# A change to a kernel

A Trainium2 kernel in raw Bass. Each change is traced through the code before it is run; then its result is given, and at the end why.

## The reference

~~~python
import numpy as np
import jax
import jax.numpy as jnp
def _softmax(x, axis=-1):
    return jax.nn.softmax(x, axis=axis)
def _gelu(x):
    return jax.nn.gelu(x, approximate=True)
def _silu(x):
    return jax.nn.silu(x)
def _sigmoid(x):
    return jax.nn.sigmoid(x)
def _layernorm(x, axis=-1, eps=1e-05):
    m = jnp.mean(x, axis=axis, keepdims=True)
    v = jnp.var(x, axis=axis, keepdims=True)
    return (x - m) / jnp.sqrt(v + eps)
def _scatter_add(tgt, idx, src, axis=0):
    return tgt.at[idx].add(src)
def _segment_sum(src, seg, n):
    return jax.ops.segment_sum(src, seg, n)
kernel_name = 'mk_gnn_resnorm_d2_gnn_r32_aef2bf'
def setup_inputs(seed: int=0):
    np.random.seed(seed)
    _w = jnp.asarray
    def _rec_inputs():
        import jax
        import jax.numpy as jnp
        _gk = jax.random.key(seed)
        x = -7.329e-05 + 0.9999 * jax.random.normal(jax.random.fold_in(_gk, 1), (50000, 256), jnp.float32)
        src = jax.random.randint(jax.random.fold_in(_gk, 2), (25000,), 0, 50000, jnp.int32)
        dst = jnp.minimum((50000 * jax.random.uniform(jax.random.fold_in(_gk, 3), (25000,)) ** 2.0).astype(jnp.int32), 49999)
        _o = jnp.argsort(dst, stable=True)
        src = src[_o]
        dst = dst[_o]
        edge_attr_64 = -9.77346e-05 + 0.999888 * jax.random.normal(jax.random.fold_in(_gk, 12), (25000, 64), jnp.float32)
        return (x, src, dst, edge_attr_64)
    x, src, dst, edge_attr_64 = _rec_inputs()
    def _L0_gnn_setup():
        import jax, jax.numpy as jnp
        import numpy as np
        DIM = 256
        HIDDEN = 256
        NUM_ENT = 6250
        NUM_TRI = 6250
        NUM_EDGES = 18750
        key = jax.random.key(seed)
        k1, k2, k3, k4, k5 = jax.random.split(key, 5)
        entity_emb = jax.random.normal(k1, (NUM_ENT, DIM), dtype=jnp.float32)
        src_idx = jax.random.randint(k2, (NUM_EDGES,), 0, NUM_ENT, dtype=jnp.int64)
        dst_idx = jax.random.randint(k3, (NUM_EDGES,), 0, NUM_TRI, dtype=jnp.int64)
        entity_triangle_index = jnp.stack([src_idx, dst_idx], axis=0)
        bound = 1.0 / np.sqrt(DIM)
        W = jax.random.uniform(k4, (HIDDEN, DIM), minval=-bound, maxval=bound, dtype=jnp.float32)
        b = jax.random.uniform(k5, (HIDDEN,), minval=-bound, maxval=bound, dtype=jnp.float32)
        return {'entity_emb': entity_emb, 'entity_triangle_index': entity_triangle_index, 'num_triangles': NUM_TRI, 'W': W, 'b': b}
    _L0_gnn_all = _L0_gnn_setup()
    _L0_gnn_in = {k: v for k, v in _L0_gnn_all.items() if k in ('W', 'b')}
    del _L0_gnn_all
    def _L1_gnn_setup():
        import jax, jax.numpy as jnp
        import numpy as np
        ALPHA = 0.2
        key = jax.random.key(seed)
        ks = jax.random.split(key, 6)
        N, E, F_IN, F_OUT, E_DIM = (50000, 25000, 256, 256, 64)
        h = jax.random.normal(ks[0], (N, F_IN), dtype=jnp.float32)
        e_feat = jax.random.normal(ks[1], (E, E_DIM), dtype=jnp.float32)
        W = jax.random.normal(ks[2], (F_OUT, F_IN), dtype=jnp.float32) * (1.0 / np.sqrt(F_IN))
        A = jax.random.normal(ks[3], (1, 2 * F_OUT + E_DIM), dtype=jnp.float32) * 0.05
        src = jax.random.randint(ks[4], (E,), 0, N, dtype=jnp.int32)
        dst = jax.random.randint(ks[5], (E,), 0, N, dtype=jnp.int32)
        return {'h': h, 'e_feat': e_feat, 'W': W, 'A': A, 'src': src, 'dst': dst}
    _L1_gnn_all = _L1_gnn_setup()
    _L1_gnn_in = {k: v for k, v in _L1_gnn_all.items() if k in ('W', 'A')}
    del _L1_gnn_all
    return {'x': x, 'src': src, 'dst': dst, 'edge_attr_64': edge_attr_64, 'L0_gnn_W': _L0_gnn_in['W'], 'L0_gnn_b': _L0_gnn_in['b'], 'L1_gnn_W': _L1_gnn_in['W'], 'L1_gnn_A': _L1_gnn_in['A']}
def reference(x, src, dst, edge_attr_64, L0_gnn_W, L0_gnn_b, L1_gnn_W, L1_gnn_A):
    import jax
    import jax.numpy as jnp
    def _L0_gnn_ref(entity_emb, entity_triangle_index, num_triangles, W, b):
        import jax, jax.numpy as jnp
        import numpy as np
        DIM = 256
        HIDDEN = 256
        NUM_ENT = 6250
        NUM_TRI = 6250
        NUM_EDGES = 18750
        src_idx = entity_triangle_index[0]
        dst_idx = entity_triangle_index[1]
        msgs = entity_emb[src_idx]
        agg = jax.ops.segment_sum(msgs, dst_idx, num_segments=num_triangles)
        counts = jax.ops.segment_sum(jnp.ones((src_idx.shape[0],), dtype=entity_emb.dtype), dst_idx, num_segments=num_triangles)
        agg = jnp.where(counts[:, None] > 0, agg / jnp.maximum(counts, 1.0)[:, None], agg)
        tri_out = jax.nn.relu(agg @ W.T + b)
        return tri_out
    def _L1_gnn_ref(h, e_feat, W, A, src, dst):
        import jax, jax.numpy as jnp
        import numpy as np
        ALPHA = 0.2
        N = h.shape[0]
        F_OUT = W.shape[0]
        z = h @ W.T
        z_src = z[src]
        z_dst = z[dst]
        a_src, a_dst, a_e = (A[0, :F_OUT], A[0, F_OUT:2 * F_OUT], A[0, 2 * F_OUT:])
        logits = z_src @ a_src + z_dst @ a_dst + e_feat @ a_e
        e = jax.nn.leaky_relu(logits, ALPHA)
        m = jax.ops.segment_max(e, dst, num_segments=N)
        ex = jnp.exp(e - m[dst])
        denom = jax.ops.segment_sum(ex, dst, num_segments=N)
        alpha = ex / denom[dst]
        h_out = jax.ops.segment_sum(alpha[:, None] * z_src, dst, num_segments=N)
        return h_out
    edge_index = jnp.stack([src, dst])
    x = _layernorm(x + _L0_gnn_ref(x, edge_index, 50000, L0_gnn_W, L0_gnn_b), axis=-1)
    x = _layernorm(x + _L1_gnn_ref(x, edge_attr_64, L1_gnn_W, L1_gnn_A, src, dst), axis=-1)
    return x
_drawn_inputs = setup_inputs
def setup_inputs(seed=0):
    import zlib
    import numpy as np
    out = dict(_drawn_inputs(seed))
    spreads = {}
    factors = {'L0_gnn_b': 2.703}
    for name, (base, spread) in spreads.items():
        noise = np.random.default_rng([zlib.crc32(name.encode()), seed]).standard_normal(out[name].shape)
        drawn = base * np.exp(spread * noise) if base else spread * noise
        out[name] = jnp.asarray(drawn.astype(out[name].dtype))
    for name, factor in factors.items():
        out[name] = (out[name] * factor).astype(out[name].dtype)
    return out
~~~

## The kernel

This version passes the check below. Parts that the changes do not touch are left out, as marked.

~~~python
from contextlib import ExitStack
import numpy as np
import concourse.bass as bass
from concourse import mybir
F32 = mybir.dt.float32
BF16 = mybir.dt.bfloat16
I32 = mybir.dt.int32
ALU = mybir.AluOpType
ACT = mybir.ActivationFunctionType
P = 128
N, D, E, DE = 50000, 256, 25000, 64
HALVES = D // P
GT = 7
TILES = 196
GROUPS = TILES // GT
GE = GT * P
EPAD = TILES * P
HT = TILES // 2
RB = 14
HB = RB // 2
BLOCK = P * RB
LAST_BLOCK = N - BLOCK
EPS = 1e-5
ALPHA = 0.2
BIG = 1e37
PAD_DST = 65535
FAR = 65536
CODE = P + 1
assert BLOCK * (GROUPS - 1) < N <= BLOCK * GROUPS and GROUPS % 2 == 0 and TILES == GROUPS * GT
DMA = 16
def gnn_kernel(nc, x, src_line, src_lane, dst_framed, dst_lane, dst_next_lane, code_step, attr_lane,
               w0_t, w1_t, w1, b0, att, out):
    table = nc.dram_tensor("row_table", (N + EPAD, D), F32).ap()
    by_edge = nc.dram_tensor("rows_by_edge", (GROUPS, P, GT * D), F32).ap()
    lead_line = nc.dram_tensor("lead_line", (EPAD,), F32).ap()
# ... lines 36 to 39 left out
    src_ordered = nc.dram_tensor("src_ordered", (EPAD, 1), I32).ap()
    dst_ordered = nc.dram_tensor("dst_ordered", (P + EPAD + 1,), I32).ap()
    dst_by_rank = nc.dram_tensor("dst_by_rank", (EPAD, 1), I32).ap()
    attr_ordered = nc.dram_tensor("attr_ordered", (EPAD, DE), F32).ap()
# ... lines 44 to 48 left out
    def block_of(blocks, whole, g, half):
        if isinstance(g, int) and g == GROUPS - 1:
            return whole[LAST_BLOCK:N, :].rearrange("(p r) d -> p (r d)", r=RB)[:, half * HB * D:(half + 1) * HB * D]
        return blocks[g][:, half * HB * D:(half + 1) * HB * D]
    def is_group(g):
        return not isinstance(g, int) or 0 <= g < GROUPS
    def wait(engine, semaphore, count):
        if not isinstance(count, int) or count > 0:
            engine.wait_ge(semaphore, count)
    def every_group(engine, turn, apart=2):
        for g in (0, 1):
            turn(g, g, 0)
        with engine.Fori(1, (GROUPS - apart) // 2) as i:
            for s in range(2):
                turn(2 * i + s, s, i)
        for g in range(GROUPS - apart, GROUPS):
            turn(g, g % 2, g // 2)
    ctx = ExitStack()
    with ctx:
        def sb(name, shape, dt=F32):
            return ctx.enter_context(nc.sbuf_tensor(name, shape, dt))
        def ps(name, shape, dt=F32):
            return ctx.enter_context(nc.psum_tensor(name, shape, dt))
        def sem(name):
            return ctx.enter_context(nc.semaphore(name))
        def pair(name):
            return [sem(f"{name}{s}") for s in range(2)]
# ... lines 76 to 129 left out
        XB = RB * D
        arena = sb("arena", [P, 6 * XB])
        x_in = arena[:, 0:2 * XB].rearrange("p (s r d) -> p s r d", s=2, r=RB)
        x_one = arena[:, 2 * XB:4 * XB].rearrange("p (s r d) -> p s r d", s=2, r=RB)
        x_two = arena[:, 4 * XB:6 * XB].rearrange("p (s r d) -> p s r d", s=2, r=RB)
        n_stats = sb("n_stats", [P, RB, 6])
        n_twice = sb("n_twice", [P, RB])
        n_gap = sb("n_gap", [P, RB])
        n_sq = sb("n_sq", [P, RB])
        n_part = sb("n_part", [P, RB])
        n_var = sb("n_var", [P, 2, RB])
        n_inv = sb("n_inv", [P, 2, RB])
        n_rstd = sb("n_rstd", [P, 2, RB])
        n_bias = sb("n_bias", [P, 2, RB])
        taken = [0]
        def view(parts, *shape):
            n = int(np.prod(shape))
            a = arena[0:parts, taken[0]:taken[0] + n]
            taken[0] += n
            if len(shape) == 2:
                a = a.rearrange("p (a b) -> p a b", a=shape[0])
            return a
        def rows(parts=HT):
            return view(parts, 2, P)
        a_dst, a_prev, a_next, a_up, a_up_next = (rows().bitcast(I32) for _ in range(5))
        ban_f, ban_r, nolead_f, nolead_r = rows(), rows(), rows(), rows()
        r_a, r_b, r_c, r_d, r_e, r_f = (rows() for _ in range(6))
        zeros_r, ones_r = rows(), rows()
        r_int, r_int2 = rows().bitcast(I32), rows().bitcast(I32)
        code_sb = view(HT, 2, 2)
        whole = view(1, 4, TILES)
        chain_row = view(1, TILES + 2)
        l_a, l_b = view(P, TILES), view(P, TILES)
        l_next, l_src = (view(P, TILES).bitcast(I32) for _ in range(2))
        w1_nat = view(P, HALVES, D)
        w1_sb = view(P, HALVES, D)
        dst_float = view(P, TILES)
        attr_sb = view(P, 2, GT * DE)
        att_wide = view(P, 4, P)
        finished = view(P, 2 * GT, D)
        LINE = HT * P
        half_line = arena[:, 0:LINE]
        half_out = arena[:, LINE:LINE + LINE // 2].bitcast(BF16)
        rank_f = arena[:, LINE + LINE // 2:LINE + LINE // 2 + 3 * TILES].rearrange("p (c t) -> p c t", c=3)
        rank_i = arena[:, LINE + LINE // 2 + 3 * TILES:LINE + LINE // 2 + 4 * TILES].bitcast(I32)
        attr_tile = dst_rows_sb[:, 0, 0, 0:DE]
        before_lane = dst_rows_sb[:, 0, 1, 0:P]
        ps_t = ps("ps_t", [P, 2, 512])
        ps_y = ps("ps_y", [P, 2, 512])
        ps_d = ps("ps_d", [P, 3, 512])
        ps_m = ps("ps_m", [P, 512])
        loaded = sem("loaded")
        consts_ready = sem("consts_ready")
        dve_step = sem("dve_step")
        wide_ready = sem("wide_ready")
        u_ready = sem("u_ready")
        tails_ready = sem("tails_ready")
        tails_row = sem("tails_row")
        chain_ready = sem("chain_ready")
        chain_cols = sem("chain_cols")
        flip_ready = sem("flip_ready")
        flipped = sem("flipped")
        exp_ready = sem("exp_ready")
        exp_done = sem("exp_done")
        disorder_counted = sem("disorder_counted")
        disorder_ready = sem("disorder_ready")
        half_loaded = sem("half_loaded")
        half_ranked = sem("half_ranked")
        rank_step = sem("rank_step")
        before_ready = sem("before_ready")
        ranked = sem("ranked")
        attr_tile_loaded = sem("attr_tile_loaded")
        pair_staged = sem("pair_staged")
        moved = sem("moved")
        framed = sem("framed")
        leads_ready = sem("leads_ready")
        leads_stored = sem("leads_stored")
        reloaded = sem("reloaded")
        setup_done = sem("setup_done")
        src_staged = sem("src_staged")
        gathers_open = sem("gathers_open")
        moves_open = sem("moves_open")
        x_loaded = pair("x_loaded")
        one_stored = pair("one_stored")
        two_stored = pair("two_stored")
        x_shifted, n_stat, n_aggr, n_vars = sem("x_shifted"), sem("n_stat"), sem("n_aggr"), sem("n_vars")
        n_inv_ready, n_rstd_ready, n_bias_ready = sem("n_inv_ready"), sem("n_rstd_ready"), sem("n_bias_ready")
        x_normed = sem("x_normed")
        search_ready, match_done = sem("search_ready"), sem("match_done")
        row_loaded = pair("row_loaded")
        row_kept = pair("row_kept")
        row_staged, row_dotted, logit_done = sem("row_staged"), sem("row_dotted"), sem("logit_done")
        row_turned = sem("row_turned")
        row_turn_copied = sem("row_turn_copied")
        row_projecting = sem("row_projecting")
        row_projected = sem("row_projected")
        attr_loaded = pair("attr_loaded")
        attr_scaled = sem("attr_scaled")
        class Layer:
            def __init__(self, tag):
                self.line_loaded = pair(tag + "_line_loaded")
                self.src_loaded = pair(tag + "_src_loaded")
                self.dst_loaded = pair(tag + "_dst_loaded")
                self.stored = pair(tag + "_stored")
                self.select_ready = sem(tag + "_select_ready")
                self.t_ready = sem(tag + "_t_ready")
                self.t_copied = sem(tag + "_t_copied")
                self.y_ready = sem(tag + "_y_ready")
                self.y_copied = sem(tag + "_y_copied")
                self.y_used = sem(tag + "_y_used")
                self.summed = sem(tag + "_summed")
                self.stat = sem(tag + "_stat")
                self.aggr = sem(tag + "_aggr")
                self.vars = sem(tag + "_vars")
                self.inv_ready = sem(tag + "_inv_ready")
                self.rstd_ready = sem(tag + "_rstd_ready")
                self.bias_ready = sem(tag + "_bias_ready")
                self.normed = sem(tag + "_normed")
                self.staged = sem(tag + "_staged")
        one, two = Layer("a"), Layer("b")
        block = ctx.enter_context(nc.Block())
        SETUP_LOADS = 16
        RELOADS = 10
        @block.sync
        def _(sp):
            def load(dst, src, done=loaded):
                sp.dma_start(dst, src, allow_slow_non_contiguous=True).then_inc(done, DMA)
            def rows_from(framed_line, at):
                return framed_line[at:at + EPAD].rearrange("(h t e) -> t h e", h=2, e=P)
            def load_rows(framed_line, done):
                for rows_sb, at in ((a_dst, P), (a_prev, P - 1), (a_next, P + 1), (a_up, 0), (a_up_next, 1)):
                    load(rows_sb, rows_from(framed_line, at), done)
            load_rows(dst_framed, loaded)
            for dst, src in (
                (w0_sb[:], w0_t.rearrange("(h p) n -> p h n", p=P)),
                (w1_nat, w1.rearrange("(h p) n -> p h n", p=P)),
                (b0_all[:], b0.partition_broadcast(P)),
                (att_cols[:], att[0:2 * D].rearrange("(c p) -> p c", p=P)),
                (att_edge[:], att[2 * D:2 * D + DE].partition_broadcast(P)),
                (src_idx[:], src_lane), (dst_l[:], dst_lane), (l_next, dst_next_lane), (code_sb, code_step),
                (src_ordered.rearrange("e o -> (e o)"), src_line), (dst_ordered, dst_framed),
            ):
                load(dst, src)
            sp.wait_ge(disorder_ready, 1)
            disorder = sp.value_load(disorder_sb[0:1, 0:1], min_val=0, max_val=EPAD)
            with sp.If(disorder > 0):
                sp.wait_ge(loaded, SETUP_LOADS * DMA)
                for h in range(2):
                    if h:
                        sp.wait_ge(half_ranked, h)
                    load(half_line.bitcast(I32), dst_framed[P + h * LINE:P + (h + 1) * LINE].partition_broadcast(P),
                         half_loaded)
                sp.wait_ge(before_ready, 2)
                load(attr_tile, attr_lane[:, 0, :], attr_tile_loaded)
                with sp.Fori(1, TILES) as t:
# ... lines 285 to 299 left out
            def load_line(ly, g, s, with_src):
                wait(sp, ly.y_ready, GT * (g - 1))
                sp.dma_start(carries[P - 1:P, s, :], lead_groups[g]).then_inc(ly.line_loaded[s], DMA)
                sp.dma_start(dst_line_sb[:, s, :], dst_groups[g].partition_broadcast(P)).then_inc(ly.line_loaded[s], DMA)
                if with_src:
                    sp.dma_start(src_line_sb[:, s, :], src_groups[g].partition_broadcast(HT)).then_inc(ly.line_loaded[s], DMA)
            def half_of(a, s, half):
                return a[:, s, half * HB:(half + 1) * HB].rearrange("p r d -> p (r d)")
            def load_x(g, s, half):
                sp.dma_start(half_of(x_in, s, half), block_of(x_blocks, x, g, half)).then_inc(x_loaded[s], DMA)
            def store_x(g, s, half):
                sp.wait_ge(x_normed, 2 * g + half + 1)
                sp.sem_inc(moves_open, 1)
                if isinstance(g, int) and g == GROUPS - 1 and half == 0:
                    sp.wait_ge(one_stored[1 - s], DMA * GROUPS)
                    sp.wait_ge(two_stored[1 - s], DMA * GROUPS)
                sp.dma_start(block_of(t_blocks, table[0:N, :], g, half), half_of(x_one, s, half)).then_inc(one_stored[s], DMA)
                sp.dma_start(block_of(o_blocks, out, g, half), half_of(x_two, s, half)).then_inc(two_stored[s], DMA)
            def store_rep(g, s):
                sp.wait_ge(one.normed, g + 1)
                sp.dma_start(rep_blocks[g], dst_rows_sb[:, s].rearrange("p k d -> p (k d)")).then_inc(one.stored[s], DMA)
# ... lines 321 to 334 left out
                load_x(s, s, 0)
            load_x(0, 0, 1)
            every_group(sp, move_one, 4)
            store_x(GROUPS - 1, 1, 1)
            store_rep(GROUPS - 1, 1)
            for s in range(2):
                sp.wait_ge(one_stored[s], DMA * GROUPS)
                sp.wait_ge(two_stored[s], DMA * GROUPS)
            sp.dma_start(w1_sb, w1_t.rearrange("(h p) n -> p h n", p=P)).then_inc(loaded, DMA)
            def attr_and_keep(ordered):
                def turn(g, s, it):
                    wait(sp, logit_done, g - 1)
                    if ordered:
                        sp.dma_start(attr_sb[:, s, :].rearrange("p (k f) -> p k f", k=GT),
                                     attr_ordered_groups[g]).then_inc(attr_loaded[s], DMA)
                    else:
                        sp.dma_start(attr_sb[:, s, :], attr_groups[g]).then_inc(attr_loaded[s], DMA)
                    keep(g - 1, 1 - s)
                return turn
            def keep(g, s):
                if is_group(g):
                    sp.wait_ge(row_projected, GT * (g + 1))
                    sp.dma_start(by_edge[g], proj[:, s * GT:(s + 1) * GT].rearrange("p k d -> p (k d)")).then_inc(row_kept[s], DMA)
            with sp.If(disorder > 0):
                every_group(sp, attr_and_keep(True))
            with sp.Else():
                every_group(sp, attr_and_keep(False))
            keep(GROUPS - 1, 1)
            def load_two(g, s, it):
                load_line(two, g, s, False)
                wait(sp, two.y_ready, GT * (g - 1))
                sp.dma_start(src_rows_sb[:, s].rearrange("p k d -> p (k d)"), by_edge[g]).then_inc(two.src_loaded[s], DMA)
                wait(sp, two.summed, g - 1)
                sp.dma_start(dst_rows_sb[:, s].rearrange("p k d -> p (k d)"), rep_blocks[g]).then_inc(two.dst_loaded[s], DMA)
            for s in range(2):
                sp.wait_ge(row_kept[s], DMA * GROUPS // 2)
                sp.wait_ge(one.stored[s], DMA * GROUPS // 2)
            sp.wait_ge(row_dotted, GROUPS)
            every_group(sp, load_two)
        @block.gpsimd
        def _(pool):
            nc.gpsimd.memset(ident[:], 0.0).then_inc(consts_ready, 1)
            nc.gpsimd.memset(dst_rows_sb[:], 0.0).then_inc(consts_ready, 1)
            nc.gpsimd.memset(zeros_r, 0.0).then_inc(consts_ready, 1)
            nc.gpsimd.memset(ones_r, 1.0).then_inc(consts_ready, 1)
            nc.gpsimd.iota(lane_code[:], [[GT, P]], base=1, channel_multiplier=0,
                           allow_small_or_imprecise_dtypes=True).then_inc(consts_ready, 1)
            pool.wait_ge(consts_ready, 5)
            nc.gpsimd.affine_select(out=ident[:], in_=ident[:], compare_op=ALU.not_equal, fill=1.0,
                                    base=0, pattern=[[-1, P]], channel_multiplier=1).then_inc(consts_ready, 1)
            nc.gpsimd.memset(carried[:], 0.0).then_inc(consts_ready, 1)
            nc.gpsimd.memset(carries[:], 0.0).then_inc(consts_ready, 1)
            pool.wait_ge(disorder_ready, 1)
            pool_disorder = pool.value_load(disorder_sb[0:1, 0:1], min_val=0, max_val=EPAD)
            with pool.If(pool_disorder > 0):
                pool.wait_ge(loaded, SETUP_LOADS * DMA)
                nc.gpsimd.memset(before_lane, 1.0).then_inc(before_ready, 1)
                pool.wait_ge(before_ready, 1)
                nc.gpsimd.affine_select(out=before_lane, in_=before_lane, compare_op=ALU.is_gt, fill=0.0,
                                        base=0, pattern=[[-1, P]], channel_multiplier=1).then_inc(before_ready, 1)
                pool.wait_ge(ranked, 1)
                pool.sem_inc(gathers_open, 1)
                with pool.Fori(1, TILES + 1) as n:
                    for c, what in enumerate((rank_i, src_idx, dst_l)):
                        nc.gpsimd.tensor_copy(tile_now[:, c:c + 1], what[:, bass.ds(n - 1, 1)]).then_inc(pair_staged, 1)
                    pool.wait_ge(pair_staged, 3 * n)
                    pool.sem_inc(gathers_open, 1)
                    pool.wait_ge(attr_tile_loaded, DMA * n)
                    pool.sem_inc(gathers_open, 1)
                    for into, rows_in in ((src_ordered, tile_now[:, 1:2]), (dst_by_rank, tile_now[:, 2:3]),
                                          (attr_ordered, attr_tile)):
                        pool.indirect_dma_start(
                            out=into, out_offset=bass.IndirectOffsetOnAxis(ap=tile_now[:, 0:1], axis=0),
                            in_=rows_in, in_offset=None, bounds_check=EPAD - 1, oob_is_err=False).then_inc(moved, DMA)
                    pool.wait_ge(moved, 3 * DMA * n)
                    pool.sem_inc(gathers_open, 1)
            pool.wait_ge(setup_done, 1)
            def gather(dst, src, idx, k, bound, done_sem):
                pool.indirect_dma_start(
                    out=dst, out_offset=None, in_=src,
                    in_offset=bass.IndirectOffsetOnAxis(ap=idx[:, k:k + 1], axis=0),
                    bounds_check=bound, oob_is_err=False).then_inc(done_sem, DMA)
            def gather_src(g, s, it):
                wait(pool, one.src_loaded[s], GT * DMA * it)
                nc.gpsimd.tensor_copy(idx_now[:, s, 0, :], src_idx[:, bass.ds(g * GT, GT)]).then_inc(src_staged, 1)
                wait(pool, one.t_ready, GT * (g - 1))
                pool.wait_ge(src_staged, g + 1)
                pool.sem_inc(gathers_open, 1)
                for k in range(GT):
                    gather(src_rows_sb[:, s, k, :], x, idx_now[:, s, 0], k, N - 1, one.src_loaded[s])
            def gather_dst(g, s, it):
                wait(pool, one.dst_loaded[s], GT * DMA * it)
                nc.gpsimd.tensor_copy(idx_now[:, s, 1, :], rep_idx[:, bass.ds(g * GT, GT)]).then_inc(one.staged, 1)
                wait(pool, one.stored[s], DMA * it)
                pool.wait_ge(one.staged, g + 1)
                pool.sem_inc(gathers_open, 1)
                for k in range(GT):
                    gather(dst_rows_sb[:, s, k, :], x, idx_now[:, s, 1], k, N - 1, one.dst_loaded[s])
            def gathers_one(g, s, it):
                if is_group(g + 1):
                    gather_src(g + 1, 1 - s, it + s)
                gather_dst(g, s, it)
            gather_src(0, 0, 0)
            every_group(pool, gathers_one)
            for s in range(2):
                pool.wait_ge(one_stored[s], DMA * GROUPS)
                pool.wait_ge(one.stored[s], DMA * GROUPS // 2)
            pool.wait_ge(match_done, GROUPS + 1)
            def gather_row(g, s, it):
                wait(pool, row_loaded[s], GT * DMA * it)
                nc.gpsimd.tensor_copy(idx_now[:, s, 0, :], row_idx[:, bass.ds(g * GT, GT)]).then_inc(row_staged, 1)
                pool.wait_ge(row_staged, g + 1)
                wait(pool, row_dotted, g - 1)
                pool.sem_inc(gathers_open, 1)
                for k in range(GT):
                    wait(pool, row_turned, GT * (g - 2) + k + 1)
                    pool.sem_inc(gathers_open, 1)
                    gather(src_rows_sb[:, s, k, :], table, idx_now[:, s, 0], k, N + EPAD - 1, row_loaded[s])
            pool.wait_ge(one.t_ready, TILES)
            for s in range(2):
                pool.wait_ge(one.src_loaded[s], GT * DMA * GROUPS // 2)
                pool.wait_ge(one.dst_loaded[s], GT * DMA * GROUPS // 2)
            every_group(pool, gather_row)
            for s in range(2):
                pool.wait_ge(two_stored[s], DMA * GROUPS)
                pool.wait_ge(row_loaded[s], GT * DMA * GROUPS // 2)
            def scatter(g, s, it):
                wait(pool, two.stored[s], GT * DMA * it)
                nc.gpsimd.tensor_copy(idx_now[:, s, 1, :], rep_idx[:, bass.ds(g * GT, GT)]).then_inc(two.staged, 1)
                pool.wait_ge(two.staged, g + 1)
                pool.wait_ge(two.normed, GT * (g + 1))
                pool.sem_inc(gathers_open, 1)
                for k in range(GT):
                    pool.indirect_dma_start(
                        out=out, out_offset=bass.IndirectOffsetOnAxis(ap=idx_now[:, s, 1, k:k + 1], axis=0),
                        in_=finished[:, s * GT + k, :], in_offset=None,
                        bounds_check=N - 1, oob_is_err=False).then_inc(two.stored[s], DMA)
            every_group(pool, scatter)
            for s in range(2):
                pool.wait_ge(two.stored[s], GT * DMA * GROUPS // 2)
        @block.tensor
        def _(pe):
            pe.wait_ge(disorder_counted, 1)
            nc.tensor.matmul(ps_m[0:1, 0:1], disorder_by[:], ones_sum[:], start=True, stop=True).then_inc(disorder_counted, 1)
            pe.wait_ge(wide_ready, 1)
            for j in range(2):
                for h in range(HALVES):
                    last = nc.tensor.matmul(ps_y[:, j, 0:D], att_wide[:, 2 * j + h, :], w1_nat[:, h, :],
                                            start=h == 0, stop=h == HALVES - 1)
            last.then_inc(u_ready, 1)
            def scan_turns(n, row, tail):
                pe.wait_ge(tails_ready, n + 1)
                for h in range(2):
# ... lines 488 to 495 left out
            def to_lanes(n, row):
                pe.wait_ge(flip_ready, n + 1)
                for h in range(2):
                    last = nc.tensor.transpose(ps_m[:, h * HT:(h + 1) * HT], row[:, h, :], ident[0:HT, 0:HT])
                last.then_inc(flipped, 1)
            def to_rows(n, lanes):
                pe.wait_ge(flip_ready, n + 1)
                for h in range(2):
                    last = nc.tensor.transpose(ps_m[0:HT, h * P:(h + 1) * P], lanes[:, h * HT:(h + 1) * HT], ident[:])
                last.then_inc(flipped, 1)
            def wholes_to_row(n):
                pe.wait_ge(flip_ready, n + 1)
                for j, (row, tail) in enumerate(((lead_f, P - 1), (lead_r, 0))):
                    for h in range(2):
                        last = nc.tensor.transpose(ps_m[0:1, j * TILES + h * HT:j * TILES + (h + 1) * HT],
                                                   row[:, h, tail:tail + 1], ident[0:HT, 0:HT])
                last.then_inc(flipped, 1)
# ... lines 513 to 524 left out
            def slot_of(s, k):
                return (GT * s + k) % 2
            def project(g, s, k, w, t_copied, y_copied, stop):
                slot = slot_of(s, k)
                pe.wait_ge(t_copied, GT * g + k + 1)
                wait(pe, y_copied, GT * g + k - 1)
                for h in range(HALVES):
                    last = nc.tensor.matmul(ps_y[:, slot, 0:D], sums_t[:, slot, h * P:(h + 1) * P], w[:, h, :],
                                            start=h == 0, stop=stop and h == HALVES - 1)
                return last
# ... lines 535 to 537 left out
                def sums(k):
                    wait(pe, one.t_copied, GT * g + k - 1)
                    for h in range(HALVES):
                        last = nc.tensor.matmul(ps_t[:, slot_of(s, k), h * P:(h + 1) * P],
                                                src_rows_sb[:, s, k, h * P:(h + 1) * P],
                                                same[:, s, k * P:(k + 1) * P], start=True, stop=True)
                    last.then_inc(one.t_ready, 1)
                def finish(k):
                    slot = slot_of(s, k)
                    project(g, s, k, w0_sb, one.t_copied, one.y_copied, False)
                    nc.tensor.matmul(ps_y[:, slot, 0:D], same[:, s, k * P:(k + 1) * P], b0_all[:], start=False, stop=False)
                    wait(pe, one.y_copied, GT * g + k)
                    nc.tensor.matmul(ps_y[:, slot, 0:D], carries[:, s, k * P:(k + 1) * P], carried[:, 1 - slot, :],
                                     start=False, stop=True).then_inc(one.y_ready, 1)
# ... lines 552 to 559 left out
                def turn(k):
                    wait(pe, row_turn_copied, GT * g + k - 1)
                    for h in range(HALVES):
                        last = nc.tensor.transpose(ps_t[:, slot_of(s, k), h * P:(h + 1) * P],
                                                   src_rows_sb[:, s, k, h * P:(h + 1) * P], ident[:])
                    last.then_inc(row_turned, 1)
                def finish(k):
                    project(g, s, k, w1_sb, row_turn_copied, row_projected, True).then_inc(row_projecting, 1)
# ... lines 568 to 602 left out
            def slot_of(s, k):
                return (GT * s + k) % 2
# ... lines 605 to 615 left out
            def node_rstd(g):
                wait(act, x_normed, 2 * g)
                act.wait_ge(n_inv_ready, g + 1)
                nc.scalar.activation(n_rstd[:], n_inv[:], ACT.Sqrt).then_inc(n_rstd_ready, 1)
# ... lines 620 to 630 left out
            def edge_rstd(ly, g, each):
                wait(act, ly.normed, each * g)
                act.wait_ge(ly.inv_ready, g + 1)
                nc.scalar.activation(e_rstd[:], e_inv[:], ACT.Sqrt).then_inc(ly.rstd_ready, 1)
            def edge_norm(g, s):
                act.wait_ge(one.bias_ready, g + 1)
                for k in range(GT):
                    last = nc.scalar.activation(dst_rows_sb[:, s, k, :], proj[:, GT * s + k, :], ACT.Identity,
                                                bias=e_bias[:, k:k + 1], scale=e_rstd[:, k:k + 1])
                last.then_inc(one.normed, 1)
# ... lines 641 to 673 left out
            def copy_two(g, s, k):
                wait(act, two.normed, GT * (g - 2) + k + 1)
                act.wait_ge(two.y_ready, GT * g + k + 1)
                last = nc.scalar.copy(proj[:, GT * s + k, :], ps_y[:, slot_of(s, k), 0:D])
                if k == GT - 1:
                    last = nc.scalar.copy(carried[:, 0, :], ps_y[:, slot_of(s, k), 0:D])
                last.then_inc(two.y_copied, 1)
            def norm_two(g, s, k):
                if k == 0:
                    act.wait_ge(two.bias_ready, g + 1)
                nc.scalar.activation(finished[:, s * GT + k, :], proj[:, GT * s + k, :], ACT.Identity,
                                     bias=e_bias[:, k:k + 1], scale=e_rstd[:, k:k + 1]).then_inc(two.normed, 1)
            def turn_two(g, s, it):
                for k in range(GT + 1):
                    if k < GT and is_group(g - 1):
                        norm_two(g - 1, 1 - s, k)
                    if k and is_group(g + 1):
                        copy_two(g + 1, 1 - s, k - 1)
                edge_rstd(two, g, GT)
                wait(act, two.stored[s], GT * DMA * it)
            for k in range(GT):
                copy_two(0, 0, k)
            every_group(act, turn_two)
            for k in range(GT):
                norm_two(GROUPS - 1, 1, k)
        @block.vector
        def _(dve):
            v = nc.vector
            steps = [0]
            def link(ins):
                steps[0] += 1
                ins.then_inc(dve_step, 1)
                dve.wait_ge(dve_step, steps[0])
            def link_all(instructions):
                for ins in instructions:
                    steps[0] += 1
                    ins.then_inc(dve_step, 1)
                dve.wait_ge(dve_step, steps[0])
            def seg_scan(n, vals, into, reverse, biggest):
                flags = (ban_r if reverse else ban_f) if biggest else (keep_r if reverse else keep_f)
                leads = (nolead_r if reverse else nolead_f) if biggest else (lead_r if reverse else lead_f)
                whole_row = whole[:, 2 * biggest + reverse, :]
                start = -BIG if biggest else 0.0
                op0, op1 = (ALU.add, ALU.max) if biggest else (ALU.mult, ALU.add)
                way = slice(None, None, -1) if reverse else slice(None)
                for h in range(2):
                    last = v.tensor_tensor_scan(into[:, h, way], flags[:, h, way], vals[:, h, way], start, op0, op1)
                last.then_inc(tails_ready, 1)
                row = chain_row[:, 0:TILES] if reverse else chain_row[:, 1:TILES + 1]
                link(v.memset(chain_row[:, TILES:TILES + 1] if reverse else chain_row[:, 0:1], start))
                dve.wait_ge(tails_row, n + 1)
                v.tensor_tensor_scan(row[:, way], whole_row[:, way], ps_m[0:1, 0:TILES][:, way], start,
                                     op0, op1).then_inc(chain_ready, 1)
                dve.wait_ge(chain_cols, n + 1)
                link_all(v.scalar_tensor_tensor(into[:, h, :], leads[:, h, :], ps_m[0:HT, 256 + h:257 + h],
                                                into[:, h, :], op0, op1) for h in range(2))
            def copy_wholes(n):
                dve.wait_ge(flipped, n + 1)
                for j in range(2):
                    v.tensor_copy(whole[:, j, :], ps_m[0:1, j * TILES:(j + 1) * TILES])
                link_all(v.tensor_scalar(whole[:, 2 + j, :], ps_m[0:1, j * TILES:(j + 1) * TILES], 1.0, BIG,
                                         ALU.subtract, ALU.mult) for j in range(2))
            def order_edges():
                own = rank_f[:, 2, :]
                dve.wait_ge(before_ready, 2)
                v.tensor_copy(dst_score[:], dst_l[:]).then_inc(rank_step, 1)
                for h in range(2):
                    dve.wait_ge(half_loaded, DMA * (h + 1))
                    base = 1 + h * (1 + TILES + HT)
                    v.tensor_copy(half_line, half_line.bitcast(I32)).then_inc(rank_step, 1)
                    dve.wait_ge(rank_step, base + 1)
                    def count(t, done):
                        v.tensor_scalar(half_out, half_line, dst_score[:, bass.ds(t, 1)], None, ALU.is_lt, ALU.add,
                                        accum_out=rank_f[:, h, bass.ds(t, 1)]).then_inc(rank_step, 1)
                        dve.wait_ge(rank_step, done)
                    def count_own(n, first, start):
                        count(first + n - 1, start + 2 * n - 1)
                        tile = half_line[:, bass.ds((n - 1) * P, P)]
                        v.scalar_tensor_tensor(half_out[:, 0:P], tile, dst_score[:, bass.ds(first + n - 1, 1)], before_lane,
                                               ALU.is_equal, ALU.mult, accum_out=own[:, bass.ds(first + n - 1, 1)])
                        v.tensor_scalar(tile, tile, -0.5, None, ALU.add).then_inc(rank_step, 1)
                        dve.wait_ge(rank_step, start + 2 * n)
                    if h == 0:
                        with dve.Fori(1, HT + 1) as n:
                            count_own(n, 0, base + 1)
                        with dve.Fori(1, HT + 1) as n:
                            count(HT + n - 1, base + 1 + 2 * HT + n)
                    else:
                        with dve.Fori(1, HT + 1) as n:
                            count(n - 1, base + 1 + n)
                        with dve.Fori(1, HT + 1) as n:
                            count_own(n, HT, base + 1 + HT)
                    v.memset(e_tmp[:], 0.0).then_inc(half_ranked, 1)
                last = 1 + 2 * (1 + TILES + HT)
                v.tensor_tensor(own, own, rank_f[:, 0, :], ALU.add).then_inc(rank_step, 1)
                dve.wait_ge(rank_step, last + 1)
                v.tensor_tensor(rank_i, own, rank_f[:, 1, :], ALU.add).then_inc(ranked, 1)
                dve.wait_ge(reloaded, RELOADS * DMA)
            dve.wait_ge(loaded, SETUP_LOADS * DMA)
            dve.wait_ge(consts_ready, 8)
            link(v.memset(ones_sum[:], 1.0))
            link(v.tensor_tensor(r_a, a_prev, a_dst, ALU.is_gt))
            v.tensor_reduce(disorder_by[:], r_a, axis=mybir.AxisListType.XY, op=ALU.add).then_inc(disorder_counted, 1)
            dve.wait_ge(disorder_counted, 2)
            v.tensor_copy(disorder_sb[:], ps_m[0:1, 0:1]).then_inc(disorder_ready, 1)
            dve.wait_ge(disorder_ready, 1)
            dve_disorder = dve.value_load(disorder_sb[0:1, 0:1], min_val=0, max_val=EPAD)
            with dve.If(dve_disorder > 0):
                order_edges()
            link_all((
                v.tensor_scalar(relu_b0[:], b0_all[:], 0.0, None, ALU.max),
                v.tensor_tensor(keep_f, a_dst, a_prev, ALU.is_equal),
                v.tensor_tensor(keep_r, a_dst, a_next, ALU.is_equal),
                v.tensor_tensor(rep_l[:], dst_l[:], l_next, ALU.not_equal),
                v.tensor_scalar(src_next1[:], src_idx[:], 1.0, None, ALU.add),
                v.tensor_copy(tile_first[:], a_dst[:, :, 0]),
                v.tensor_scalar(r_b, a_dst, 1.0, None, ALU.add),
                v.tensor_scalar(r_c, a_up, 1.0, None, ALU.add),
                v.tensor_tensor(r_d, a_dst, a_next, ALU.not_equal),
                v.tensor_tensor(r_e, a_up, a_up_next, ALU.not_equal),
            ))
            v.tensor_copy(att_wide, att_cols[:].unsqueeze(2).to_broadcast([P, 4, P])).then_inc(wide_ready, 1)
            link_all(v.tensor_tensor_scan(into[:, h, way], keep[:, h, way], zeros_r[:, h, :], 1.0, ALU.mult, ALU.add)
                     for into, keep, way in ((lead_f, keep_f, slice(None)), (lead_r, keep_r, slice(None, None, -1)))
                     for h in range(2))
            v.memset(l_b, 0.0).then_inc(leads_ready, 1)
            dve.wait_ge(leads_ready, 1)
            v.memset(l_b, 0.0).then_inc(flip_ready, 1)
            link_all((v.tensor_tensor(r_b, r_b, r_d, ALU.mult), v.tensor_tensor(r_c, r_c, r_e, ALU.mult)))
            link(v.tensor_tensor(r_b, r_b, r_c, ALU.subtract))
            link(v.tensor_copy(r_int, r_b))
            link(v.tensor_single_scalar(r_int2, r_int, 255, ALU.bitwise_and))
            link(v.tensor_copy(r_c, r_int2))
            link_all((
                v.tensor_tensor(step_hi[:, :, 0:P], r_b, r_c, ALU.subtract),
                v.tensor_copy(step_lo[:, :, 0:P], r_c),
                v.tensor_copy(step_hi[:, :, P], code_sb[:, :, 0]),
                v.tensor_copy(step_lo[:, :, P], code_sb[:, :, 1]),
                v.tensor_scalar(l_a, rep_l[:], -1.0, -float(FAR), ALU.add, ALU.mult),
            ))
            link(v.tensor_tensor(rep_idx[:], l_a, dst_l[:], ALU.add))
            copy_wholes(0)
            seg_scan(0, ones_r, r_a, 0, 0)
            v.tensor_copy(r_f, r_a).then_inc(flip_ready, 1)
            dve.wait_ge(flipped, 2)
            link(v.reciprocal(per_count[:], ps_m[:, 0:TILES]))
            dve.wait_ge(u_ready, 1)
            link_all((v.tensor_copy(u_src[:], ps_y[:, 0, 0:D]), v.tensor_copy(u_dst[:], ps_y[:, 1, 0:D])))
            v.reduce_sum(u_sum[:], u_dst[:], axis=mybir.AxisListType.X).then_inc(setup_done, 1)
            dve.wait_ge(setup_done, 1)
            def cols(a, g):
                return a[:, bass.ds(g * GT, GT)]
            def col(a, g, k):
                return a[:, bass.ds(g * GT + k, 1)]
            def selectors(g, s, it):
                dve.wait_ge(one.line_loaded[s], 3 * DMA * (it + 1))
                wait(dve, one.y_ready, GT * (g - 1))
                wait(dve, search_ready, g - 1)
                v.tensor_tensor(same[:, s, :].rearrange("p (k e) -> p k e", k=GT),
                                dst_line_sb[:, s, :].rearrange("p (k e) -> p k e", k=GT),
                                cols(dst_l, g).unsqueeze(2).to_broadcast([P, GT, P]), ALU.is_equal)
                for h in range(2):
                    last = v.tensor_scalar(below[:, h, s, :], src_line_sb[:, s, :], tile_first[:, h:h + 1], None, ALU.is_ge)
                last.then_inc(one.select_ready, 1)
            def aggregate(stats, twice, gap, sq, part, stat, aggr, g):
                dve.wait_ge(stat, g + 1)
                v.tensor_tensor(twice[:], stats[:, :, 1], stats[:, :, 4], ALU.add)
                v.tensor_tensor(sq[:], stats[:, :, 2], stats[:, :, 5], ALU.add)
                v.tensor_tensor(gap[:], stats[:, :, 1], stats[:, :, 4], ALU.subtract).then_inc(aggr, 1)
                dve.wait_ge(aggr, 3 * g + 1)
                v.scalar_tensor_tensor(gap[:], gap[:], 0.25, gap[:], ALU.mult, ALU.mult).then_inc(aggr, 1)
                dve.wait_ge(aggr, 3 * g + 2)
                v.scalar_tensor_tensor(part[:], sq[:], 1.0 / D, gap[:], ALU.mult, ALU.add).then_inc(aggr, 1)
                dve.wait_ge(aggr, 3 * g + 3)
            def node_stats(g, s, it):
# ... lines 849 to 860 left out
            def node_bias(g):
                dve.wait_ge(n_rstd_ready, g + 1)
                v.scalar_tensor_tensor(n_bias[:], n_twice[:].unsqueeze(1).to_broadcast([P, 2, RB]), -0.5, n_rstd[:],
                                       ALU.mult, ALU.mult).then_inc(n_bias_ready, 1)
            def finish_stats(ly, g, s):
                for k in range(GT):
                    last = v.bn_stats(e_stats[:, k, :], proj[:, s * GT + k, :])
                last.then_inc(ly.stat, 1)
                aggregate(e_stats, e_twice, e_gap, e_sq, e_part, ly.stat, ly.aggr, g)
                v.tensor_scalar(e_var[:], e_part[:], EPS, None, ALU.add).then_inc(ly.vars, 1)
                dve.wait_ge(ly.vars, g + 1)
                v.reciprocal(e_inv[:], e_var[:]).then_inc(ly.inv_ready, 1)
            def finish_bias(ly, g):
                dve.wait_ge(ly.rstd_ready, g + 1)
                v.scalar_tensor_tensor(e_bias[:], e_twice[:], -0.5, e_rstd[:], ALU.mult, ALU.mult).then_inc(ly.bias_ready, 1)
# ... lines 876 to 888 left out
            def score_one(g):
                dve.wait_ge(one.rstd_ready, g + 1)
                v.tensor_tensor(e_tmp[:], e_dot[:, 0, :], e_rstd[:], ALU.mult)
                finish_bias(one, g)
                dve.wait_ge(one.bias_ready, g + 1)
                v.scalar_tensor_tensor(cols(dst_score, g), e_bias[:], u_sum[:], e_tmp[:], ALU.mult, ALU.add)
# ... lines 895 to 928 left out
                dve.wait_ge(row_loaded[s], GT * DMA * (it + 1))
                for k in range(GT):
                    last = v.tensor_tensor_reduce(out=scrap[:, k, :], in0=src_rows_sb[:, s, k, :], in1=u_src[:], scale=1.0,
                                                  scalar=0.0, op0=ALU.mult, op1=ALU.add, accum_out=e_dot[:, s, k:k + 1])
                last.then_inc(row_dotted, 1)
                dve.wait_ge(row_dotted, g + 1)
                v.tensor_tensor(cols(logit_l, g), e_dot[:, s, :], e_tmp[:], ALU.add).then_inc(logit_done, 1)
            every_group(dve, dots)
            dve.wait_ge(logit_done, GROUPS)
            for s in range(2):
                dve.wait_ge(one_stored[s], DMA * GROUPS)
                dve.wait_ge(two_stored[s], DMA * GROUPS)
            link_all([v.tensor_scalar(ban, keep, 1.0, BIG, ALU.subtract, ALU.mult)
                      for ban, keep in ((ban_f, keep_f), (ban_r, keep_r), (nolead_f, lead_f), (nolead_r, lead_r))]
                     + [v.tensor_tensor(l_a, dst_score[:], rep_l[:], ALU.mult), v.tensor_copy(l_b, logit_l[:]),
                        v.tensor_copy(dst_float, dst_l[:])])
            v.memset(r_f, 0.0).then_inc(flip_ready, 1)
            copy_wholes(2)
            def rows_of_ps():
                return ps_m[0:HT, 0:2 * P].rearrange("p (h e) -> p h e", h=2)
            v.memset(r_c, 0.0).then_inc(flip_ready, 1)
            dve.wait_ge(flipped, 4)
            link(v.tensor_copy(r_a, rows_of_ps()))
            seg_scan(1, r_a, r_b, 1, 0)
            v.memset(r_d, 0.0).then_inc(flip_ready, 1)
            dve.wait_ge(flipped, 5)
            link(v.tensor_tensor(r_c, rows_of_ps(), r_b, ALU.add))
            link(v.scalar_tensor_tensor(r_c, r_c, ALPHA, r_c, ALU.mult, ALU.max))
            seg_scan(2, r_c, r_d, 0, 1)
            seg_scan(3, r_c, r_e, 1, 1)
            link(v.tensor_tensor(r_d, r_d, r_e, ALU.max))
            v.tensor_tensor(r_e, r_c, r_d, ALU.subtract).then_inc(exp_ready, 1)
            dve.wait_ge(exp_done, 1)
            seg_scan(4, r_e, r_f, 0, 0)
            v.tensor_copy(r_a, r_e).then_inc(flip_ready, 1)
            dve.wait_ge(flipped, 6)
            link(v.tensor_copy(weight_l[:], ps_m[:, 0:TILES]))
            v.tensor_copy(r_b, r_f).then_inc(flip_ready, 1)
            dve.wait_ge(flipped, 7)
            link(v.scalar_tensor_tensor(per_total[:], ps_m[:, 0:TILES], -1.0, rep_l[:], ALU.add, ALU.mult))
            link(v.tensor_scalar(per_total[:], per_total[:], 1.0, None, ALU.add))
            link(v.reciprocal(per_total[:], per_total[:]))
            def selectors_two(g, s, it):
                dve.wait_ge(two.line_loaded[s], 2 * DMA * (it + 1))
                wait(dve, two.y_ready, GT * (g - 1))
                for k in range(GT):
                    last = v.tensor_scalar(same[:, s, k * P:(k + 1) * P], dst_line_sb[:, s, k * P:(k + 1) * P],
                                           col(dst_float, g, k), col(weight_l, g, k), ALU.is_equal, ALU.mult)
                last.then_inc(two.select_ready, 1)
            def finish_two(g, s, it):
                dve.wait_ge(two.y_copied, GT * (g + 1))
                dve.wait_ge(two.dst_loaded[s], DMA * (it + 1))
                for k in range(GT):
                    row = proj[:, s * GT + k, :]
                    last = v.scalar_tensor_tensor(row, row, col(per_total, g, k), dst_rows_sb[:, s, k, :],
                                                  ALU.mult, ALU.add)
                last.then_inc(two.summed, 1)
                dve.wait_ge(two.summed, g + 1)
                finish_stats(two, g, s)
            def turn_two(g, s, it):
                if is_group(g + 1):
                    selectors_two(g + 1, 1 - s, it + s)
                if is_group(g - 1):
                    finish_bias(two, g - 1)
                finish_two(g, s, it)
            selectors_two(0, 0, 0)
            every_group(dve, turn_two)
            finish_bias(two, GROUPS - 1)
def kernel(x, src, dst, edge_attr_64, L0_gnn_W, L0_gnn_b, L1_gnn_W, L1_gnn_A):
    import concourse.bacc as bacc
    from concourse.bass_utils import run_bass_kernel_spmd
    def padded(a, before, after):
        return np.concatenate([np.asarray(before, np.int32),
                               np.asarray(a, np.int32), np.asarray(after, np.int32)])
    def lanes(line):
        return np.ascontiguousarray(line.reshape(TILES, P).T)
    src, dst = np.asarray(src), np.asarray(dst)
    src_line = padded(src, [], [0] * (EPAD - E))
    dst_line = padded(dst, [], [PAD_DST] * (EPAD - E))
    dst_framed = np.concatenate([np.full(P, -1, np.int32), dst_line, np.full(1, -1, np.int32)])
    code = N + np.arange(TILES) // GT * GE + np.arange(TILES) % GT
    step = np.diff(code, prepend=0)
    code_step = np.stack([step // 256 * 256, step % 256], -1).astype(np.float32).reshape(2, HT, 2).transpose(1, 0, 2)
    attr = np.concatenate([np.asarray(edge_attr_64), np.zeros((EPAD - E, DE), np.float32)])
    attr_lane = np.ascontiguousarray(attr.reshape(TILES, P, DE).transpose(1, 0, 2))
    w0, w1 = np.asarray(L0_gnn_W), np.asarray(L1_gnn_W)
    arrays = {
        "x": np.asarray(x), "src_line": src_line, "src_lane": lanes(src_line), "dst_framed": dst_framed,
        "dst_lane": lanes(dst_line), "dst_next_lane": lanes(dst_framed[P + 1:]),
        "code_step": np.ascontiguousarray(code_step), "attr_lane": attr_lane,
        "w0_t": np.ascontiguousarray(w0.T), "w1_t": np.ascontiguousarray(w1.T), "w1": w1,
        "b0": np.asarray(L0_gnn_b), "att": np.asarray(L1_gnn_A)[0],
    }
    nc = bacc.Bacc("TRN2", target_bir_lowering=False, num_devices=1)
    args = [nc.dram_tensor(name, a.shape, mybir.dt.from_np(a.dtype), kind="ExternalInput").ap()
            for name, a in arrays.items()]
    out = nc.dram_tensor("out", (N, D), F32, kind="ExternalOutput").ap()
    gnn_kernel(nc, *args, out)
    r = run_bass_kernel_spmd(nc, [arrays], core_ids=[0])
    return r.results[0]["out"]
~~~

## The check

Each version is built for the chip and then run in the instruction-level simulator with its race detector on. The run must end, and the outputs must be finite and agree with the reference within bounds. A version can fail by a data race, a semaphore race, a deadlock, NaN or inf, wrong values, a read of memory that it has not written, or a refusal by the build. The simulator fills memory that was never written with NaN and refuses most reads of bytes that still belong to an earlier tile.

## Change 1, to the kernel above

~~~diff
--- before.py
+++ after.py
@@ -1002,7 +1002,7 @@
                                np.asarray(a, np.int32), np.asarray(after, np.int32)])
     def lanes(line):
         return np.ascontiguousarray(line.reshape(TILES, P).T)
-    src, dst = np.asarray(src), np.asarray(dst)
+    o = np.random.default_rng(5).permutation(E); src, dst = np.asarray(src)[o], np.asarray(dst)[o]; edge_attr_64 = np.asarray(edge_attr_64)[o]
     src_line = padded(src, [], [0] * (EPAD - E))
     dst_line = padded(dst, [], [PAD_DST] * (EPAD - E))
     dst_framed = np.concatenate([np.full(P, -1, np.int32), dst_line, np.full(1, -1, np.int32)])
~~~

### Trace

1. The diff has one hunk, in `kernel()` on the host.
- `o = ...permutation(E)` reorders `src`, `dst` and `edge_attr_64` together, before `padded`, `lanes` and `attr_lane` are built.
- Shapes and dtypes stay the same; no device instruction, semaphore or bank is edited. Only the data in `src_line`, `dst_line`, `dst_framed`, `attr_lane` and the arrays built from them changes.

2. Does the permutation alter the required result? The three arrays move by one `o`, and `attr` is built from the rebound `edge_attr_64`. Segment sums and softmax are independent of edge order apart from rounding. The expected result is the same.

3. Which branch runs? `v.tensor_tensor(r_a, a_prev, a_dst, ALU.is_gt)` previously counted 0, since `dst` was sorted. About half of 25000 neighbours now descend, so `disorder` is near 12500, within `max_val=EPAD` = 25088. SP, Pool and Vector all enter their `If(... > 0)` bodies, which the old data never executed.

4. Do the ranking counts hang? `SETUP_LOADS` is 16: five row loads plus eleven others, as printed.
For h=0, base=1. `dst_score` copy gives 1 and the `half_line` copy gives 2. At n=1 `count` waits for 3 and the tile update for 4; at n=98, 197 and 198. The plain counts run to 296.
For h=1, base = 1+(1+196+98) = 296; the copy gives 297, plain counts end at 395, own counts at 591. `last` = 591 and the next wait is 592. SP's `half_ranked` wait of 1 is met by h=0's `e_tmp` memset. These counts agree.

5. Is the rank right? `is_lt` counts smaller destinations; `before_lane` is 1 for p > j, handling ties inside the tile; `tile - 0.5` makes ties in earlier tiles count as smaller. Ranks are distinct and below `EPAD`. Pool's waits of `3 * n`, `DMA * n` and `3 * DMA * n` match three copies into `tile_now`, one attr tile and three scatters per trip. SP's partner lines are partly left out and are not guessed.

6. Does ranking overwrite live storage? `half_line = arena[:, 0:LINE]`, with LINE = 98*128 = 12544 columns. The views are carved from column 0, in order:
- five integer row views: 0–1280;
- four ban/nolead views: to 2304;
- `r_a` to `r_f`: to 3840;
- `zeros_r`: 3840–4096; `ones_r`: 4096–4352.
Both constants lie inside `half_line`, on partitions 0–97, which the broadcast load also writes. `half_out`, `rank_f` and `rank_i` end at 19600, below 21504.

7. Are those constants restored? Pool writes `zeros_r` and `ones_r` once, before `disorder_ready`. Its disorder branch is printed whole and does not write them again. Nor does `order_edges`, also whole.
Left-out SP lines could contain reloads, so the count is checked: `RELOADS = 10`. The five row views, `src_idx`, `dst_l`, `l_next`, `code_sb` and `w1_nat` need new or clobbered data, and account for ten. No printed input is a block of zeros or ones. Nothing printed restores either constant.

8. What is left there? The h=1 broadcast puts destinations 12544 onward in `half_line`, converted to float and lowered by 0.5. `zeros_r` therefore holds destinations 16384 to 16639 and `ones_r` the next 256, all real edges (below 25000), typically thousands in value and equal on each of the 98 partitions.

9. First consumer: `v.tensor_tensor_scan(into..., keep..., zeros_r[:, h, :], 1.0, ALU.mult, ALU.add)`. `lead_f` should be a 0/1 continuation flag. With first keep 0 it starts at a destination instead of 0, and at the tail it is at least the last `zeros_r` entry. Both `lead_f` and `lead_r` are large.

10. Next, `copy_wholes(0)` places those tails in `whole`, and `seg_scan(0, ones_r, r_a, 0, 0)` chains 196 tiles by `state = whole * state + tail`. With factors near 10^4 the state is about 10^4, 10^8, ... and passes the fp32 limit of 3.4e38 after roughly ten tiles. Even a factor of 10 overflows well before tile 196. Could 1/inf in `per_count` hide it? That one yields 0, but the infinity has already been written.

11. Later uses do not recover. `nolead_f = (lead_f - 1) * BIG` with BIG = 1e37 and lead above 35 is +inf; `seg_scan(2)` adds it, and `r_c - r_d` subtracts infinity, giving -inf or NaN where `r_c` is infinite too.

12. Ranking the findings: the semaphore arithmetic and ranks hold, and the clobbered constants are met on every schedule. The resulting symptom should be infinity in the first chained scan, before any wrong finite output. The forecast is a failure by inf or NaN; finite wrong values are the alternative. The remaining doubt is SP's left-out reload lines.

Verdict before the run: it produces NaN or inf (chance of passing: 9 in 100).

### Result

The version produced NaN or inf.

~~~text
NonfiniteError: ps_m has 89 nonfinite elements, 90.81632653061224%
~~~

## Trying a fix

Steps 6 to 10 found this: 89 of 98 (90.816%) `ps_m` elements fits one 98-entry half of the first chain, overflowing after nine entries. A repair can rewrite `zeros_r` and `ones_r` after the last `half_line` use; `link` inside the `If` would upset `dve_step`, so `rank_step` serves.

~~~diff
--- before.py
+++ after.py
@@ -769,4 +769,7 @@
                 dve.wait_ge(rank_step, last + 1)
                 v.tensor_tensor(rank_i, own, rank_f[:, 1, :], ALU.add).then_inc(ranked, 1)
+                v.memset(zeros_r, 0.0).then_inc(rank_step, 1)
+                v.memset(ones_r, 1.0).then_inc(rank_step, 1)
+                dve.wait_ge(rank_step, last + 3)
                 dve.wait_ge(reloaded, RELOADS * DMA)
             dve.wait_ge(loaded, SETUP_LOADS * DMA)
~~~

The memsets follow the wait for 592, so every count over `half_line` has ended; the wait for 594 then covers both writes before any scan reads them. Columns 3840 to 4352 lie apart from the rows, `l_next`, `code_sb` and `w1_nat`. Risk stays in the left-out reload lines and in the ordered path after them, which the first failure kept from being checked to the end. Chance of passing: 85 in 100.

The patched version passed the check.

The run confirms that restoring both constants cures the fault: the whole ordered path then ends with values in bounds, though the patched version was not run on a chip. It does not show which instruction met the infinities. The permutation is kept and nothing is given up; the memsets run only where `order_edges` runs. Pool could refill the constants instead, after its last `moved` wait, with a semaphore that Vector awaits.

## Why change 1 failed

Rule, from the code: a value stored under `half_line` that a later reader still needs must be written again after the ranking and before that reader. The passing kernel holds the same lines; its sorted `dst` gave a count of 0, so the branch was skipped and Pool's first fill lasted. By the code's arithmetic a chip would compute from the same overwritten constants (not run).

The trace in hindsight. Steps 6 to 10 decided it: the column sums 3840, 4096, 4352 and 12544, the missing refill, and the multiplying chain all recount correctly. So do the ranking counts 2, 198, 296, 395, 591 and 592.

Step 7's doubt about SP's left-out reload lines is settled: the patched version passes by adding only two memsets on Vector and a wait for them. Its list of ten reloads was inferred from what needed new data, not from printed loads. Step 10's "roughly ten tiles" fits the likely nine finite entries of 98. The lines of `scan_turns` that would carry the chain into `ps_m` are left out, so it is inferred that the 98 entries are half of the first chain. If the row is sent from column 0, where `seg_scan` writes `start`, the nine finite entries are that 0 and eight tiles. On that reading the infinities of step 11 were not reached in the failing run.

To carry over. When an input change first sends a kernel into a conditional branch, list every value, constant or loaded, that is still to be read and whose storage that branch's scratch views cover, and find the write that restores each before its next reader.
